# A change to a kernel

A Trainium2 kernel in Tile for eight cores. Each change is traced through the code before it is run; then its result is given, and at the end why.

## The inputs

From the reference program:

~~~python
kernel_name = 'mk_seq_postln_d1_jaxref_r8_f10af3'
~~~

The reference program's inputs, by name, type and shape, before any split over the cores:

~~~text
L0_attn_x: bfloat16 [4, 512, 128]
L0_attn_W_qkv: bfloat16 [384, 128]
L0_attn_W_out: bfloat16 [128, 128]
L0_ffn_gate_w: bfloat16 [64, 128]
L0_ffn_gate_bias: bfloat16 [64]
L0_ffn_Wg: bfloat16 [64, 88, 128]
L0_ffn_Wu: bfloat16 [64, 88, 128]
L0_ffn_Wd: bfloat16 [64, 128, 88]
L0_ffn_Sg: bfloat16 [176, 128]
L0_ffn_Su: bfloat16 [176, 128]
L0_ffn_Sd: bfloat16 [128, 176]
~~~

## The kernel

This version passes the check below.

~~~python
import numpy as np
import ml_dtypes
import concourse.bass as bass
from concourse import mybir
F32 = mybir.dt.float32
BF = mybir.dt.bfloat16
F16 = mybir.dt.float16
ACT = mybir.ActivationFunctionType
ALU = mybir.AluOpType
CORES = ("core_a", "core_b", "hbm")
SC = 0.0625
DEN_MIN = 1e-6 * (8.0 ** 0.5) * SC
def input_shard_spec():
    return {
        "L0_attn_x": (("core_a", "core_b"), None, None),
        "L0_ffn_Wg": (CORES, None, None),
        "L0_ffn_Wu": (CORES, None, None),
        "L0_ffn_Wd": (CORES, None, None),
        "L0_ffn_Sg": (CORES, None),
        "L0_ffn_Su": (CORES, None),
        "L0_ffn_Sd": (None, CORES),
    }
def _tables():
    p = np.arange(128)
    causal = (p[:, None] <= p[None, :]) * SC
    head = (p[:, None] // 8 == np.arange(16)[None, :]) * SC
    blk = np.repeat(head[:, :, None], 9, axis=2).reshape(128, 144)
    jm = (p[:, None] // 8 % 4 == np.arange(4)[None, :]).astype(np.float32)
    fl = np.tile(np.array([[0.0, 1.0]], np.float32), (128, 1))
    c32 = np.concatenate([jm, fl], axis=1).astype(np.float32)
    tab = np.concatenate([causal.astype(np.float16), blk.astype(np.float16),
                          np.ascontiguousarray(c32).view(np.float16)], axis=1)
    e2 = np.zeros((65, 8, 128))
    for c in range(8):
        for r in range(120):
            e2[8 * c + r % 8, c, r] = 1.0
        e2[64, c, 120:] = 1.0
    return np.ascontiguousarray(tab), e2.reshape(65, 1024).astype(ml_dtypes.bfloat16)
def kernel(tc, ins, outs):
    nc = tc.nc
    PE, DVE, ACTE, POOL, SP = nc.tensor, nc.vector, nc.scalar, nc.gpsimd, nc.sync
    ins = {k: v[tuple(slice(None) for _ in v.shape)] for k, v in ins.items()}
    out = outs[0][:, :, :]
    tab_np, e2_np = _tables()
    tab_d = nc.inline_tensor(tab_np, "ctab")
    e2_d = nc.inline_tensor(e2_np, "e2tab")
    x_d = ins["L0_attn_x"]
    from contextlib import ExitStack
    with ExitStack() as es:
        cst = es.enter_context(tc.sbuf_pool(name="cst", bufs=1))
        wk = es.enter_context(tc.sbuf_pool(name="wk", bufs=1))
        rot = es.enter_context(tc.sbuf_pool(name="rot", bufs=6))
        ps = es.enter_context(tc.psum_pool(name="ps", bufs=7))
        pacc = es.enter_context(tc.psum_pool(name="pacc", bufs=1))
        def bank(dt=F32):
            return ps.tile([128, 512 if dt == F32 else 1024], dt, name="bank", tag="bank")
        wA = wk.tile([128, 8, 768], BF, name="wA")
        wB = wk.tile([128, 8, 768], BF, name="wB")
        wD = wk.tile([128, 8, 768], BF, name="wD")
        every = wk.tile([128, 8, 256], BF, name="every")
        cc = es.enter_context(tc.collective(replica_groups=[list(range(8))],
                                            shared_outs=[wA[:], wD[:], wB[:], every[:]], sems=4))
        es.enter_context(tc.manual_schedule())
        def send(k, dst, src):
            n = cc.remote_dma_broadcast_einops(dst[:], src, remote_sem=cc.sems[k], repeat="R p f -> S p R f")
            cc.wait_inc(cc.sems[k], n, acquire=[dst[:]])
        xs = wk.tile([128, 4, 128], BF, name="xs")
        wq = wk.tile([128, 3, 128], BF, name="wq")
        natG = wk.tile([128, 768], BF, name="natG")
        natU = wk.tile([128, 768], BF, name="natU")
        natD = wk.tile([128, 768], BF, name="natD")
        tab = cst.tile([128, 284], F16, name="tab")
        wo = wk.tile([128, 128], BF, name="wo")
        gw = wk.tile([64, 128], BF, name="gw")
        gbias = cst.tile([128, 64], BF, name="gbias")
        e2 = cst.tile([65, 8, 128], BF, name="e2")
        SP.dma_start(out=xs[:], in_=x_d[0].rearrange("(p c) e -> p c e", p=128))
        ACTE.dma_start(out=wq[:], in_=ins["L0_attn_W_qkv"].rearrange("(s o) e -> o s e", o=128))
        DVE.memset(natG[96:128, :], 0.0)
        DVE.memset(natU[96:128, :], 0.0)
        DVE.memset(natD[:], 0.0)
        gu = []
        for nat, w, s in ((natG, "L0_ffn_Wg", "L0_ffn_Sg"), (natU, "L0_ffn_Wu", "L0_ffn_Su")):
            W = ins[w].rearrange("e i h -> e (i h)")
            S = ins[s].rearrange("i h -> (i h)")
            gu.append([(nat[0:112, :], W[:, 0:14 * 768].rearrange("e (i f) -> i e f", i=14)),
                       (nat[112:120, 0:512], W[:, 14 * 768:88 * 128]),
                       (nat[120:123, :], S[0:3 * 768].rearrange("(r f) -> r f", r=3)),
                       (nat[123:124, 0:512], S[3 * 768:22 * 128].rearrange("(r f) -> r f", r=1))])
        def ld(eng, w, k):
            eng.dma_start(out=gu[w][k][0], in_=gu[w][k][1])
        ld(ACTE, 1, 0)
        ACTE.preload_act_table(ACT.Exp)
        ld(SP, 0, 0)
        SP.dma_start(out=tab[:], in_=tab_d[:, :])
        ld(SP, 0, 1)
        ld(SP, 1, 1)
        for w in range(2):
            for k in (2, 3):
                ld(SP, w, k)
        SP.dma_start(out=wo[:], in_=ins["L0_attn_W_out"])
        SP.dma_start(out=gw[:], in_=ins["L0_ffn_gate_w"])
        SP.dma_start(out=gbias[:], in_=ins["L0_ffn_gate_bias"].partition_broadcast(128))
        SP.dma_start(out=e2[:], in_=e2_d[:, :].rearrange("k (c r) -> k c r", c=8))
        idb = cst.tile([128, 128], BF, name="idb")
        idh = cst.tile([128, 128], F16, name="idh")
        idf = cst.tile([128, 128], F32, name="idf")
        neg = cst.tile([128, 128], BF, name="neg")
        def ident(t):
            POOL.memset(t[:], 0.0)
            POOL.affine_select(out=t[:], in_=t[:], compare_op=ALU.not_equal, fill=1.0,
                               base=0, pattern=[[-1, 128]], channel_multiplier=1)
        ident(idb)
        nD = natD[:].rearrange("h (e i) -> h e i", e=8)
        POOL.dma_start(out=nD[:, :, 0:88], in_=ins["L0_ffn_Wd"].rearrange("e h i -> h e i"))
        POOL.dma_start(out=nD[:, 0:3, 90:96], in_=ins["L0_ffn_Sd"][:, 0:18].rearrange("h (r t) -> h r t", t=6))
        POOL.dma_start(out=nD[:, 3, 90:94], in_=ins["L0_ffn_Sd"][:, 18:22])
        POOL.memset(neg[:], 0.0)
        POOL.affine_select(out=neg[:], in_=neg[:], compare_op=ALU.is_ge, fill=-1.0e30,
                           base=0, pattern=[[1, 128]], channel_multiplier=-1)
        POOL.tensor_copy(idh[:], idb[:])
        ident(idf)
        ones = cst.tile([1, 128], BF, name="ones")
        mone = cst.tile([128, 1], F32, name="mone")
        V = wk.tile([128, 4, 16, 9], F16, name="V")
        DVE.memset(ones[:], 1.0)
        DVE.memset(mone[:], -1.0)
        DVE.memset(V[:, :, :, 8:9], 1.0)
        one512 = ones[:].unsqueeze(1).to_broadcast([1, 4, 128])
        one256 = ones[:].unsqueeze(1).to_broadcast([1, 2, 128])
        half_dv = DVE.partition_id() % 2
        wqT = wk.tile([128, 384], BF, name="wqT")
        pb = bank(BF)
        for c in range(4):
            PE.transpose(pb[:, c * 128:(c + 1) * 128], xs[:, c, :], idb[:])
        pbt = pb[:, 0:512].rearrange("p (c t) -> p t c", c=4)
        xo = wk.tile([128, 256], BF, name="xo")
        xp = wk.tile([128, 256], BF, name="xp")
        DVE.tensor_copy(xo[:].rearrange("p (t c) -> p t c", c=4), pbt[:, bass.ds(half_dv * 64, 64), :])
        DVE.tensor_copy(xp[:].rearrange("p (t c) -> p t c", c=4), pbt[:, 0:64, :])
        pb = bank(BF)
        for c in range(3):
            PE.transpose(pb[:, c * 128:(c + 1) * 128], wq[:, c, :], idb[:])
        ACTE.copy(wqT[:], pb[:, 0:384])
        own = xo[:]
        pqk = bank()
        PE.matmul(pqk[:].rearrange("p (a b) -> p a b", b=128), lhsT=ones[:], rhs=one512, start=True, stop=False,
                  skip_group_check=True)
        PE.matmul(pqk[:, 0:256], lhsT=wqT[:, 0:128], rhs=own, start=False, stop=False, skip_group_check=True)
        PE.matmul(pqk[:, 256:512], lhsT=wqT[:, 128:256], rhs=own, start=False, stop=True, skip_group_check=True)
        qkT = wk.tile([128, 512], F16, name="qkT")
        eqk = wk.tile([128, 512], F32, name="eqk")
        ACTE.activation(eqk[:], pqk[:], ACT.Exp, bias=mone[:])
        DVE.scalar_tensor_tensor(qkT[:], eqk[:], 1.0, pqk[:], op0=ALU.min, op1=ALU.max)
        jm = tab[:, 272:280].bitcast(F32)
        fl = tab[:, 280:284].bitcast(F32)
        qx = wk.tile([128, 4, 256], F16, name="qx")
        for j in range(4):
            if j < 2:
                DVE.tensor_scalar(qx[:, j, :], qkT[:, 0:256], jm[:, j:j + 1], None, op0=ALU.mult)
            else:
                ACTE.activation(qx[:, j, :], qkT[:, 0:256], ACT.Copy, scale=jm[:, j:j + 1])
        K = wk.tile([128, 4, 128], F16, name="K")
        for g in (1, 0):
            pkv = bank()
            for c in range(2):
                lt = (xp, xo)[g][:, c * 128:(c + 1) * 128]
                PE.matmul(pkv[:, c * 256:(c + 1) * 256], lhsT=lt, rhs=wqT[:, 128:384], start=(c == 0), stop=False,
                          skip_group_check=True)
                PE.matmul(pkv[:, c * 256:c * 256 + 128], lhsT=ones[:], rhs=ones[:],
                          start=False, stop=(c == 1), skip_group_check=True)
            pv = pkv[:].rearrange("p (c s d) -> p c s d", c=2, s=2)
            ek = rot.tile([128, 2, 128], F32, name="ek")
            ACTE.activation(ek[:], pv[:, :, 0, :], ACT.Exp, bias=mone[:])
            DVE.scalar_tensor_tensor(K[:, 2 * g:2 * g + 2, :], ek[:], 1.0, pv[:, :, 0, :], op0=ALU.min, op1=ALU.max)
            ACTE.copy(V[:, 2 * g:2 * g + 2, :, 0:8], pv[:, :, 1, :].rearrange("p c (h d) -> p c h d", h=16))
        mines = [wk.tile([128, 768], BF, name=f"mine{k}") for k in range(3)]
        def wtrans(w, nat):
            pb = bank(BF)
            for t in range(6):
                if w < 2:
                    src = nat[:, t * 128:(t + 1) * 128]
                else:
                    src = natP[:, t, :]
                PE.transpose(pb[:, t * 128:(t + 1) * 128], src, idb[:])
            return pb
        att = [wk.tile([128, 4, 4, 128], F16, name=f"att{c}") for c in range(2)]
        causal4 = tab[:, 0:128].unsqueeze(1).to_broadcast([128, 4, 128])
        neg4 = neg[:].unsqueeze(1).to_broadcast([128, 4, 128])
        sbanks = {}
        def premask(c, r):
            pa = bank()
            PE.matmul(pa[:].rearrange("p (j l) -> p j l", j=4), lhsT=idb[:], rhs=neg4, start=True, stop=False)
            sbanks[c, r] = pa
        def scores(c, r):
            on_act = (c, r) in sbanks
            pa = sbanks[c, r] if on_act else bank()
            pa3 = pa[:].rearrange("p (j l) -> p j l", j=4)
            PE.matmul(pa3, lhsT=qkT[32 * r:32 * r + 32, 256 + c * 128:256 + (c + 1) * 128],
                      rhs=qx[32 * r:32 * r + 32, :, c * 128:(c + 1) * 128], start=not on_act, stop=True)
            if on_act:
                ACTE.activation(att[c][:, r], pa3, ACT.Relu, scale=SC)
            else:
                DVE.tensor_tensor(att[c][:, r], pa3, causal4, op=ALU.mult)
        natP = wk.tile([128, 6, 128], BF, name="natP")
        for a in (0, 3):
            POOL.tensor_copy(natP[:, a:a + 3, :].rearrange("h t (i e) -> h t i e", e=8),
                             natD[:].rearrange("h (e i t) -> h t i e", e=8, t=6)[:, a:a + 3])
        premask(0, 1)
        premask(0, 3)
        pG = wtrans(0, natG)
        scores(0, 0)
        scores(0, 1)
        scores(0, 2)
        scores(0, 3)
        pU = wtrans(1, natU)
        ACTE.copy(mines[0][:, 0:384], pG[:, 0:384])
        DVE.tensor_copy(mines[0][:, 384:768], pU[:, 0:384])
        send(0, wA, mines[0][:])
        premask(1, 1)
        premask(1, 3)
        scores(1, 0)
        scores(1, 1)
        pD = wtrans(2, natD)
        DVE.tensor_copy(mines[1][:], pD[:, 0:768])
        send(1, wD, mines[1][:])
        scores(1, 2)
        scores(1, 3)
        ACTE.copy(mines[2][:, 0:384], pG[:, 384:768])
        ACTE.copy(mines[2][:, 384:768], pU[:, 384:768])
        send(2, wB, mines[2][:])
        flag = cst.tile([128, 1], F32, name="flag")
        DVE.tensor_copy(flag[:], fl[:, bass.ds(half_dv, 1)])
        smask = cst.tile([128, 288], F16, name="smask")
        DVE.tensor_scalar(smask[:, 0:144], tab[:, 128:272], flag[:], None, op0=ALU.mult)
        DVE.tensor_copy(smask[:, 144:288], tab[:, 128:272])
        pS = bank()
        Vf = V[:].rearrange("p c h d -> p c (h d)")
        PE.matmul(pS[:, 0:144], lhsT=K[:, 0, :], rhs=Vf[:, 0, :], start=True, stop=False, skip_group_check=True)
        PE.matmul(pS[:, 0:144], lhsT=K[:, 1, :], rhs=Vf[:, 1, :], start=False, stop=False, skip_group_check=True)
        PE.matmul(pS[:, 144:288], lhsT=K[:, 2, :], rhs=Vf[:, 2, :], start=False, stop=True, skip_group_check=True)
        S = wk.tile([128, 288], F16, name="S")
        DVE.tensor_tensor(S[:], pS[:, 0:288], smask[:], op=ALU.mult)
        pb = bank(BF)
        PE.transpose(pb[:, 0:128], wo[:], idb[:])
        PE.transpose(pb[:, 128:192], gw[:], idb[0:64, 0:64])
        woT = wk.tile([128, 128], F16, name="woT")
        gwT = wk.tile([128, 64], F32, name="gwT")
        ACTE.copy(woT[:], pb[:, 0:128])
        ACTE.copy(gwT[:], pb[:, 128:192])
        pn = bank()
        for c in range(2):
            qc = qkT[:, c * 128:(c + 1) * 128]
            po = pn[:, c * 144:(c + 1) * 144]
            PE.matmul(po, lhsT=qc, rhs=S[:, 0:144], start=(c == 0), stop=False, skip_group_check=True)
            if c == 1:
                PE.matmul(po, lhsT=qc, rhs=S[:, 144:288], start=False, stop=False, skip_group_check=True)
            for h in range(16):
                PE.matmul(po[:, h * 9:(h + 1) * 9], lhsT=att[c][:, h // 4, h % 4, :], rhs=V[:, 2 + c, h, :],
                          start=False, stop=(h == 15 and c == 1), skip_group_check=True)
        py = bank()
        for c in range(2):
            PE.matmul(py[:, c * 128:(c + 1) * 128], lhsT=xo[:, c * 128:(c + 1) * 128], rhs=idb[:],
                      start=(c == 0), stop=False, skip_group_check=True)
        ACTE.preload_act_table(ACT.Silu)
        pnv = pn[:, 0:288].rearrange("p (g d) -> p g d", d=9)
        rden = wk.tile([128, 32], F32, name="rden")
        DVE.tensor_scalar(rden[:], pnv[:, :, 8], DEN_MIN, None, op0=ALU.max)
        DVE.reciprocal(rden[:], rden[:])
        ao = wk.tile([128, 2, 128], F16, name="ao")
        DVE.tensor_tensor(ao[:].rearrange("p c (h d) -> p (c h) d", d=8), pnv[:, :, 0:8],
                          rden[:].unsqueeze(2).to_broadcast([128, 32, 8]), op=ALU.mult)
        pb = ps.tile([128, 1024], F16, name="bank16", tag="bank")
        for c in range(2):
            PE.transpose(pb[:, c * 128:(c + 1) * 128], ao[:, c, :], idh[:])
        aoT = wk.tile([128, 256], F16, name="aoT")
        DVE.tensor_copy(aoT[:], pb[:, 0:256])
        for c in range(2):
            PE.matmul(py[:, c * 128:(c + 1) * 128], lhsT=aoT[:, c * 128:(c + 1) * 128], rhs=woT[:],
                      start=False, stop=(c == 1), skip_group_check=True)
        mhalf = cst.tile([128, 2], F32, name="mhalf")
        POOL.memset(mhalf[:], -0.5)
        def layernorm(y, dst, nm):
            st = wk.tile([128, 2, 6], F32, name=nm + "st")
            mv = wk.tile([128, 2, 2], F32, name=nm + "mv")
            for c in range(2):
                DVE.bn_stats(st[:, c, :], y[c])
            for c in range(2):
                DVE.bn_aggr(mv[:, c, :], st[:, c, :])
            rs = wk.tile([128, 2], F32, name=nm + "rs")
            DVE.tensor_scalar(rs[:], mv[:, :, 1], 1e-5, None, op0=ALU.add)
            POOL.tensor_tensor(rs[:], rs[:], mhalf[:], op=ALU.pow)
            for c in range(2):
                DVE.tensor_scalar(dst[:, c, :], y[c], mv[:, c, 0:1], rs[:, c:c + 1],
                                  op0=ALU.subtract, op1=ALU.mult)
        x1 = wk.tile([128, 2, 128], F32, name="x1")
        layernorm([py[:, 0:128], py[:, 128:256]], x1, "n1")
        pf = bank()
        for c in range(2):
            PE.transpose(pf[:, c * 128:(c + 1) * 128], x1[:, c, :], idf[:])
        xb = wk.tile([128, 256], BF, name="xb")
        xf = wk.tile([128, 256], F32, name="xf")
        ACTE.copy(xb[:], pf[:, 0:256])
        DVE.tensor_copy(xf[:], pf[:, 0:256])
        pO = pacc.tile([128, 256], F32, name="pO")
        pairs = []
        for buf in (wA, wB):
            tl = [(c, t) for c in range(8) for t in range(3)]
            for k in range(0, 24, 2):
                pairs.append((buf[:].rearrange("p c (w t r) -> p c w t r", w=2, t=3), tl[k:k + 2],
                              0 if buf is wA else 3))
        n = len(pairs)
        ms = wk.tile([128, n, 512], BF, name="ms")
        rwx = wk.tile([128, 8, 256], BF, name="rwx")
        gu_banks = {}
        def gu_mm(i):
            W, tl, tb = pairs[i]
            pg, pu = bank(), bank()
            for w, pp in ((0, pg), (1, pu)):
                for k, (c, t) in enumerate(tl):
                    PE.matmul(pp[:, k * 256:(k + 1) * 256], lhsT=W[:, c, w, t, :], rhs=xb[:], start=True, stop=True)
            gu_banks[i] = (pg, pu)
        def act_part(i, evac):
            pg, pu = gu_banks[i]
            s = rot.tile([128, 512], BF, name="s")
            ACTE.activation(s[:], pg[:], ACT.Silu)
            u = pu
            if evac:
                u = rot.tile([128, 512], BF, name="u")
                ACTE.copy(u[:], pu[:])
            gu_banks[i] = (s, u)
        def mul_part(i, eng):
            s, u = gu_banks.pop(i)
            eng.tensor_tensor(ms[:, i, :], s[:], u[:], op=ALU.mult)
        hs = {}
        def hh_part(i, eng):
            W, tl, tb = pairs[i]
            c0, c1 = tl[0][0], tl[1][0]
            hh = rot.tile([128, 2, 256], BF, name="hh")
            r2 = rwx[:, c0, :].unsqueeze(1).to_broadcast([128, 2, 256]) if c0 == c1 else rwx[:, c0:c1 + 1, :]
            eng.tensor_tensor(hh[:], ms[:, i, :].rearrange("p (k t) -> p k t", k=2), r2, op=ALU.mult)
            hs[i] = hh
        def down(i):
            W, tl, tb = pairs[i]
            hh = hs.pop(i)
            for k, (c, t) in enumerate(tl):
                hv = hh[:, k, :].rearrange("p (t b) -> p b t", b=2)
                for b in range(2):
                    PE.matmul(pO[:, b * 128:(b + 1) * 128], lhsT=hv[:, b, :], rhs=wD[:, c, (tb + t) * 128:(tb + t + 1) * 128],
                              start=False, stop=(i == n - 1 and k == 1 and b == 1), skip_group_check=True)
        pl = bank()
        sc = wk.tile([128, 2, 64], F32, name="sc")
        th = wk.tile([128, 2, 64], F32, name="th")
        gb2 = cst.tile([128, 64], F32, name="gb2")
        sf = wk.tile([128, 2, 64], F32, name="sf")
        m8 = wk.tile([128, 16, 8], F32, name="m8")
        gs = wk.tile([128, 2, 8], F32, name="gs")
        g8 = wk.tile([128, 2, 8], F32, name="g8")
        gr = wk.tile([128, 2, 8], F32, name="gr")
        mk = wk.tile([128, 2, 64], F32, name="mk")
        t8 = wk.tile([128, 2, 8], F32, name="t8")
        tr = wk.tile([128, 2, 64], F32, name="tr")
        sel = wk.tile([128, 2, 64], F32, name="sel")
        ws = wk.tile([128, 2], F32, name="ws")
        rw = wk.tile([128, 2, 64], BF, name="rw")
        rwT = wk.tile([65, 256], BF, name="rwT")
        POOL.memset(rwT[64:65, :], 1.0)
        sfg = sf[:].rearrange("p c (g e) -> p (c g) e", e=8)
        def r_router():
            for c in range(2):
                PE.matmul(pl[:, c * 64:(c + 1) * 64], lhsT=xf[:, c * 128:(c + 1) * 128], rhs=gwT[:],
                          start=True, stop=True)
            for b in range(2):
                PE.matmul(pO[:, b * 128:(b + 1) * 128], lhsT=xf[:].rearrange("p (t b) -> p b t", b=2)[:, b, :],
                          rhs=idf[:], start=(b == 0), stop=False, skip_group_check=True)
            ACTE.activation(th[:], pl[:, 0:128].rearrange("p (c e) -> p c e", c=2), ACT.Tanh, scale=0.5)
        def r0():
            DVE.tensor_scalar(sc[:], th[:], 0.5, 0.5, op0=ALU.mult, op1=ALU.add)
            DVE.tensor_tensor(sf[:], sc[:], gbias[:].unsqueeze(1).to_broadcast([128, 2, 64]), op=ALU.add)
        def r1():
            for g in range(16):
                DVE.max(out=m8[:, g, :], in_=sfg[:, g, :])
        def r2():
            DVE.tensor_tensor(gs[:].rearrange("p c g -> p (c g)"), m8[:, :, 0], m8[:, :, 1], op=ALU.add)
        def r3():
            for c in range(2):
                DVE.max(out=g8[:, c, :], in_=gs[:, c, :])
        def r4():
            DVE.memset(g8[:, :, 4:8], -3.0e38)
            for c in range(2):
                DVE.match_replace(out=gr[:, c, :], in_to_replace=g8[:, c, :], in_values=gs[:, c, :],
                                  imm_value=-1.0e38)
        def r5():
            DVE.scalar_tensor_tensor(mk[:].rearrange("p c (g e) -> p (c g) e", e=8),
                                     gr[:].rearrange("p c g -> p (c g)").unsqueeze(2).to_broadcast([128, 16, 8]),
                                     -1.0e38, sfg, op0=ALU.is_equal, op1=ALU.mult)
        def r6():
            for c in range(2):
                DVE.max(out=t8[:, c, :], in_=mk[:, c, :])
        def r7():
            for c in range(2):
                DVE.match_replace(out=tr[:, c, :], in_to_replace=t8[:, c, :], in_values=mk[:, c, :],
                                  imm_value=-1.0e38)
        def r8():
            for c in range(2):
                DVE.scalar_tensor_tensor(sel[:, c, :], tr[:, c, :], -1.0e38, sc[:, c, :], op0=ALU.is_equal,
                                         op1=ALU.mult, accum_out=ws[:, c:c + 1])
        def r9():
            DVE.tensor_scalar(ws[:], ws[:], 1e-20, None, op0=ALU.add)
        def r10():
            DVE.reciprocal(ws[:], ws[:])
        def r11():
            for c in range(2):
                DVE.tensor_scalar(rw[:, c, :], sel[:, c, :], ws[:, c:c + 1], 2.5, op0=ALU.mult, op1=ALU.mult)
        def r12():
            pb = bank(BF)
            for c in range(2):
                PE.transpose(pb[0:64, c * 128:(c + 1) * 128], rw[:, c, :], idb[:])
            DVE.tensor_copy(rwT[0:64, :], pb[0:64, 0:256])
        def r13(q):
            pe = bank()
            for k in range(2):
                PE.matmul(pe[:, k * 256:(k + 1) * 256], lhsT=e2[:, 2 * q + k, :], rhs=rwT[:], start=True, stop=True)
            (ACTE.copy if q % 2 else DVE.tensor_copy)(rwx[:, 2 * q:2 * q + 2, :].rearrange("p c t -> p (c t)"), pe[:])
        EARLY = 9
        gu_mm(0)
        r_router()
        act_part(0, True)
        mul_part(0, POOL)
        steps = {1: [r0, r1], 2: [r2, r3, r4], 3: [r5, r6], 4: [r7, r8], 5: [r9, r10], 6: [r11]}
        for i in range(1, EARLY):
            gu_mm(i)
            if i == 7:
                r12()
            y = i < 6
            act_part(i, y)
            for f in steps.get(i, []):
                f()
            mul_part(i, POOL if y else DVE)
        for q in range(4):
            r13(q)
        done, sent, have = 0, 0, EARLY
        def hh_some(k):
            nonlocal done
            for _ in range(k):
                if done < have:
                    hh_part(done, POOL if done % 3 == 2 else DVE)
                    done += 1
        hh_some(1)
        for i in range(EARLY, n):
            gu_mm(i)
            while sent < done - 1:
                down(sent)
                sent += 1
            act_part(i, i % 2 == 0)
            hh_some(1)
            mul_part(i, DVE)
            have = i + 1
            hh_some(1 if i % 3 else 0)
        while done < n:
            hh_some(2)
            while sent < done - 1:
                down(sent)
                sent += 1
        while sent < n:
            down(sent)
            sent += 1
        fin = wk.tile([128, 2, 128], BF, name="fin")
        layernorm([pO[:, 0:128], pO[:, 128:256]], fin, "n2")
        send(3, every, fin[:].rearrange("p c e -> p (c e)"))
        of = out.rearrange("b t e -> (b t) e").rearrange("(r p b) e -> p r (b e)", r=8, b=2)
        SP.dma_start(out=of, in_=every[:])
~~~

## The check

Each version is built for the chip and then run in the instruction-level simulator with its race detector on. The run must end, and the outputs must be finite and agree with the reference within bounds. A version can fail by a data race, a semaphore race, a deadlock, NaN or inf, wrong values, a read of memory that it has not written, or a refusal by the build. The simulator fills memory that was never written with NaN and refuses most reads of bytes that still belong to an earlier tile. Tile gives a tile its slot at its first write; tiles of one tag take their slots in the order in which the code first writes them, while other ready work may be reordered; a deadlock over slots is found when the kernel is built.

## Change 1, to the kernel above

~~~diff
--- before.py
+++ after.py
@@ -75,7 +75,9 @@
         gbias = cst.tile([128, 64], BF, name="gbias")
         e2 = cst.tile([65, 8, 128], BF, name="e2")
         SP.dma_start(out=xs[:], in_=x_d[0].rearrange("(p c) e -> p c e", p=128))
-        ACTE.dma_start(out=wq[:], in_=ins["L0_attn_W_qkv"].rearrange("(s o) e -> o s e", o=128))
+        ACTE.dma_start(out=wq[:], in_=ins["L0_attn_W_qkv"].rearrange("(o s) e -> o s e", o=128))
+        warm = cst.tile([128, 512], BF, name="warm")
+        DVE.memset(warm[:], 0.0)
         DVE.memset(natG[96:128, :], 0.0)
         DVE.memset(natU[96:128, :], 0.0)
         DVE.memset(natD[:], 0.0)
@@ -111,13 +113,13 @@
             POOL.affine_select(out=t[:], in_=t[:], compare_op=ALU.not_equal, fill=1.0,
                                base=0, pattern=[[-1, 128]], channel_multiplier=1)
         ident(idb)
+        POOL.memset(neg[:], 0.0)
+        POOL.affine_select(out=neg[:], in_=neg[:], compare_op=ALU.is_ge, fill=-1.0e30,
+                           base=0, pattern=[[1, 128]], channel_multiplier=-1)
         nD = natD[:].rearrange("h (e i) -> h e i", e=8)
         POOL.dma_start(out=nD[:, :, 0:88], in_=ins["L0_ffn_Wd"].rearrange("e h i -> h e i"))
         POOL.dma_start(out=nD[:, 0:3, 90:96], in_=ins["L0_ffn_Sd"][:, 0:18].rearrange("h (r t) -> h r t", t=6))
         POOL.dma_start(out=nD[:, 3, 90:94], in_=ins["L0_ffn_Sd"][:, 18:22])
-        POOL.memset(neg[:], 0.0)
-        POOL.affine_select(out=neg[:], in_=neg[:], compare_op=ALU.is_ge, fill=-1.0e30,
-                           base=0, pattern=[[1, 128]], channel_multiplier=-1)
         POOL.tensor_copy(idh[:], idb[:])
         ident(idf)
         ones = cst.tile([1, 128], BF, name="ones")
@@ -126,49 +128,68 @@
         DVE.memset(ones[:], 1.0)
         DVE.memset(mone[:], -1.0)
         DVE.memset(V[:, :, :, 8:9], 1.0)
-        one512 = ones[:].unsqueeze(1).to_broadcast([1, 4, 128])
-        one256 = ones[:].unsqueeze(1).to_broadcast([1, 2, 128])
         half_dv = DVE.partition_id() % 2
+        pO = pacc.tile([128, 512], F32, name="pO")
+        def fill(k, w=512):
+            for _ in range(k):
+                PE.matmul(pO[:, 0:w], lhsT=warm[:, 0:128], rhs=warm[:, 0:w], start=True, stop=True)
+        fill(4)
+        pqk = bank()
+        PE.matmul(pqk[:].rearrange("p (a b) -> p a b", b=128), lhsT=ones[:],
+                  rhs=ones[:].unsqueeze(1).to_broadcast([1, 4, 128]), start=True, stop=False, skip_group_check=True)
+        pkvs = {}
+        for g in (1, 0):
+            pkvs[g] = bank()
+            PE.matmul(pkvs[g][:].rearrange("p (c s d) -> p c s d", c=2, s=2)[:, :, 0, :], lhsT=ones[:],
+                      rhs=ones[:].unsqueeze(1).to_broadcast([1, 2, 128]), start=True, stop=False,
+                      skip_group_check=True)
         wqT = wk.tile([128, 384], BF, name="wqT")
+        xo = wk.tile([128, 256], BF, name="xo")
+        xp = wk.tile([128, 256], BF, name="xp")
         pb = bank(BF)
         for c in range(4):
             PE.transpose(pb[:, c * 128:(c + 1) * 128], xs[:, c, :], idb[:])
         pbt = pb[:, 0:512].rearrange("p (c t) -> p t c", c=4)
-        xo = wk.tile([128, 256], BF, name="xo")
-        xp = wk.tile([128, 256], BF, name="xp")
         DVE.tensor_copy(xo[:].rearrange("p (t c) -> p t c", c=4), pbt[:, bass.ds(half_dv * 64, 64), :])
         DVE.tensor_copy(xp[:].rearrange("p (t c) -> p t c", c=4), pbt[:, 0:64, :])
         pb = bank(BF)
         for c in range(3):
             PE.transpose(pb[:, c * 128:(c + 1) * 128], wq[:, c, :], idb[:])
-        ACTE.copy(wqT[:], pb[:, 0:384])
-        own = xo[:]
-        pqk = bank()
-        PE.matmul(pqk[:].rearrange("p (a b) -> p a b", b=128), lhsT=ones[:], rhs=one512, start=True, stop=False,
-                  skip_group_check=True)
-        PE.matmul(pqk[:, 0:256], lhsT=wqT[:, 0:128], rhs=own, start=False, stop=False, skip_group_check=True)
-        PE.matmul(pqk[:, 256:512], lhsT=wqT[:, 128:256], rhs=own, start=False, stop=True, skip_group_check=True)
+        ACTE.copy(wqT[:].rearrange("p (o s) -> p o s", s=3), pb[:, 0:384].rearrange("p (s o) -> p o s", s=3))
+        neg4 = neg[:].unsqueeze(1).to_broadcast([128, 4, 128])
+        sbanks = {}
+        def premask(c, r):
+            pa = bank()
+            PE.matmul(pa[:].rearrange("p (j l) -> p j l", j=4), lhsT=idb[:], rhs=neg4, start=True, stop=False)
+            sbanks[c, r] = pa
+        premask(0, 1)
+        premask(0, 3)
+        PE.matmul(pqk[:, 0:256], lhsT=wqT[:, 0:128], rhs=xo[:], start=False, stop=False, skip_group_check=True)
+        PE.matmul(pqk[:, 256:512], lhsT=wqT[:, 128:256], rhs=xo[:], start=False, stop=True, skip_group_check=True)
         qkT = wk.tile([128, 512], F16, name="qkT")
         eqk = wk.tile([128, 512], F32, name="eqk")
-        ACTE.activation(eqk[:], pqk[:], ACT.Exp, bias=mone[:])
-        DVE.scalar_tensor_tensor(qkT[:], eqk[:], 1.0, pqk[:], op0=ALU.min, op1=ALU.max)
+        flag = cst.tile([128, 1], F32, name="flag")
+        smask = cst.tile([128, 288], F16, name="smask")
         jm = tab[:, 272:280].bitcast(F32)
         fl = tab[:, 280:284].bitcast(F32)
+        DVE.tensor_copy(flag[:], fl[:, bass.ds(half_dv, 1)])
+        DVE.tensor_scalar(smask[:, 0:144], tab[:, 128:272], flag[:], None, op0=ALU.mult)
+        DVE.tensor_copy(smask[:, 144:288], tab[:, 128:272])
         qx = wk.tile([128, 4, 256], F16, name="qx")
-        for j in range(4):
-            if j < 2:
-                DVE.tensor_scalar(qx[:, j, :], qkT[:, 0:256], jm[:, j:j + 1], None, op0=ALU.mult)
-            else:
-                ACTE.activation(qx[:, j, :], qkT[:, 0:256], ACT.Copy, scale=jm[:, j:j + 1])
         K = wk.tile([128, 4, 128], F16, name="K")
+        for h in range(2):
+            hv = slice(h * 256, h * 256 + 256)
+            ACTE.activation(eqk[:, hv], pqk[:, hv], ACT.Exp, bias=mone[:])
+            DVE.scalar_tensor_tensor(qkT[:, hv], eqk[:, hv], 1.0, pqk[:, hv], op0=ALU.min, op1=ALU.max)
+            if h == 0:
+                for j in range(4):
+                    DVE.tensor_scalar(qx[:, j, :], qkT[:, 0:256], jm[:, j:j + 1], None, op0=ALU.mult)
         for g in (1, 0):
-            pkv = bank()
+            pkv = pkvs[g]
             for c in range(2):
                 lt = (xp, xo)[g][:, c * 128:(c + 1) * 128]
-                PE.matmul(pkv[:, c * 256:(c + 1) * 256], lhsT=lt, rhs=wqT[:, 128:384], start=(c == 0), stop=False,
+                PE.matmul(pkv[:, c * 256:(c + 1) * 256], lhsT=lt, rhs=wqT[:, 128:384], start=False, stop=(c == 1),
                           skip_group_check=True)
-                PE.matmul(pkv[:, c * 256:c * 256 + 128], lhsT=ones[:], rhs=ones[:],
-                          start=False, stop=(c == 1), skip_group_check=True)
             pv = pkv[:].rearrange("p (c s d) -> p c s d", c=2, s=2)
             ek = rot.tile([128, 2, 128], F32, name="ek")
             ACTE.activation(ek[:], pv[:, :, 0, :], ACT.Exp, bias=mone[:])
@@ -186,19 +207,18 @@
             return pb
         att = [wk.tile([128, 4, 4, 128], F16, name=f"att{c}") for c in range(2)]
         causal4 = tab[:, 0:128].unsqueeze(1).to_broadcast([128, 4, 128])
-        neg4 = neg[:].unsqueeze(1).to_broadcast([128, 4, 128])
-        sbanks = {}
-        def premask(c, r):
-            pa = bank()
-            PE.matmul(pa[:].rearrange("p (j l) -> p j l", j=4), lhsT=idb[:], rhs=neg4, start=True, stop=False)
-            sbanks[c, r] = pa
-        def scores(c, r):
-            on_act = (c, r) in sbanks
-            pa = sbanks[c, r] if on_act else bank()
-            pa3 = pa[:].rearrange("p (j l) -> p j l", j=4)
-            PE.matmul(pa3, lhsT=qkT[32 * r:32 * r + 32, 256 + c * 128:256 + (c + 1) * 128],
-                      rhs=qx[32 * r:32 * r + 32, :, c * 128:(c + 1) * 128], start=not on_act, stop=True)
-            if on_act:
+        def scores(c):
+            pas = {}
+            for r in range(4):
+                on_act = (c, r) in sbanks
+                pas[r] = sbanks[c, r] if on_act else bank()
+                PE.matmul(pas[r][:].rearrange("p (j l) -> p j l", j=4),
+                          lhsT=qkT[32 * r:32 * r + 32, 256 + c * 128:256 + (c + 1) * 128],
+                          rhs=qx[32 * r:32 * r + 32, :, c * 128:(c + 1) * 128], start=not on_act, stop=True)
+            return pas
+        def mask(c, r, pas):
+            pa3 = pas[r][:].rearrange("p (j l) -> p j l", j=4)
+            if (c, r) in sbanks:
                 ACTE.activation(att[c][:, r], pa3, ACT.Relu, scale=SC)
             else:
                 DVE.tensor_tensor(att[c][:, r], pa3, causal4, op=ALU.mult)
@@ -206,34 +226,14 @@
         for a in (0, 3):
             POOL.tensor_copy(natP[:, a:a + 3, :].rearrange("h t (i e) -> h t i e", e=8),
                              natD[:].rearrange("h (e i t) -> h t i e", e=8, t=6)[:, a:a + 3])
-        premask(0, 1)
-        premask(0, 3)
+        pa0 = scores(0)
         pG = wtrans(0, natG)
-        scores(0, 0)
-        scores(0, 1)
-        scores(0, 2)
-        scores(0, 3)
         pU = wtrans(1, natU)
+        for r in range(4):
+            mask(0, r, pa0)
         ACTE.copy(mines[0][:, 0:384], pG[:, 0:384])
         DVE.tensor_copy(mines[0][:, 384:768], pU[:, 0:384])
         send(0, wA, mines[0][:])
-        premask(1, 1)
-        premask(1, 3)
-        scores(1, 0)
-        scores(1, 1)
-        pD = wtrans(2, natD)
-        DVE.tensor_copy(mines[1][:], pD[:, 0:768])
-        send(1, wD, mines[1][:])
-        scores(1, 2)
-        scores(1, 3)
-        ACTE.copy(mines[2][:, 0:384], pG[:, 384:768])
-        ACTE.copy(mines[2][:, 384:768], pU[:, 384:768])
-        send(2, wB, mines[2][:])
-        flag = cst.tile([128, 1], F32, name="flag")
-        DVE.tensor_copy(flag[:], fl[:, bass.ds(half_dv, 1)])
-        smask = cst.tile([128, 288], F16, name="smask")
-        DVE.tensor_scalar(smask[:, 0:144], tab[:, 128:272], flag[:], None, op0=ALU.mult)
-        DVE.tensor_copy(smask[:, 144:288], tab[:, 128:272])
         pS = bank()
         Vf = V[:].rearrange("p c h d -> p c (h d)")
         PE.matmul(pS[:, 0:144], lhsT=K[:, 0, :], rhs=Vf[:, 0, :], start=True, stop=False, skip_group_check=True)
@@ -241,71 +241,92 @@
         PE.matmul(pS[:, 144:288], lhsT=K[:, 2, :], rhs=Vf[:, 2, :], start=False, stop=True, skip_group_check=True)
         S = wk.tile([128, 288], F16, name="S")
         DVE.tensor_tensor(S[:], pS[:, 0:288], smask[:], op=ALU.mult)
-        pb = bank(BF)
-        PE.transpose(pb[:, 0:128], wo[:], idb[:])
-        PE.transpose(pb[:, 128:192], gw[:], idb[0:64, 0:64])
-        woT = wk.tile([128, 128], F16, name="woT")
-        gwT = wk.tile([128, 64], F32, name="gwT")
-        ACTE.copy(woT[:], pb[:, 0:128])
-        ACTE.copy(gwT[:], pb[:, 128:192])
-        pn = bank()
-        for c in range(2):
+        premask(1, 1)
+        premask(1, 3)
+        pa1 = scores(1)
+        for r in range(4):
+            mask(1, r, pa1)
+        pD = wtrans(2, natD)
+        def numer(c):
+            pn = bank()
+            po = pn[:, 0:144]
             qc = qkT[:, c * 128:(c + 1) * 128]
-            po = pn[:, c * 144:(c + 1) * 144]
-            PE.matmul(po, lhsT=qc, rhs=S[:, 0:144], start=(c == 0), stop=False, skip_group_check=True)
+            PE.matmul(po, lhsT=qc, rhs=S[:, 0:144], start=True, stop=False, skip_group_check=True)
             if c == 1:
                 PE.matmul(po, lhsT=qc, rhs=S[:, 144:288], start=False, stop=False, skip_group_check=True)
             for h in range(16):
                 PE.matmul(po[:, h * 9:(h + 1) * 9], lhsT=att[c][:, h // 4, h % 4, :], rhs=V[:, 2 + c, h, :],
-                          start=False, stop=(h == 15 and c == 1), skip_group_check=True)
-        py = bank()
-        for c in range(2):
-            PE.matmul(py[:, c * 128:(c + 1) * 128], lhsT=xo[:, c * 128:(c + 1) * 128], rhs=idb[:],
-                      start=(c == 0), stop=False, skip_group_check=True)
-        ACTE.preload_act_table(ACT.Silu)
-        pnv = pn[:, 0:288].rearrange("p (g d) -> p g d", d=9)
-        rden = wk.tile([128, 32], F32, name="rden")
-        DVE.tensor_scalar(rden[:], pnv[:, :, 8], DEN_MIN, None, op0=ALU.max)
-        DVE.reciprocal(rden[:], rden[:])
+                          start=False, stop=(h == 15), skip_group_check=True)
+            return po.rearrange("p (h d) -> p h d", d=9)
+        rden = wk.tile([128, 2, 16], F32, name="rden")
         ao = wk.tile([128, 2, 128], F16, name="ao")
-        DVE.tensor_tensor(ao[:].rearrange("p c (h d) -> p (c h) d", d=8), pnv[:, :, 0:8],
-                          rden[:].unsqueeze(2).to_broadcast([128, 32, 8]), op=ALU.mult)
-        pb = ps.tile([128, 1024], F16, name="bank16", tag="bank")
-        for c in range(2):
-            PE.transpose(pb[:, c * 128:(c + 1) * 128], ao[:, c, :], idh[:])
-        aoT = wk.tile([128, 256], F16, name="aoT")
-        DVE.tensor_copy(aoT[:], pb[:, 0:256])
-        for c in range(2):
-            PE.matmul(py[:, c * 128:(c + 1) * 128], lhsT=aoT[:, c * 128:(c + 1) * 128], rhs=woT[:],
-                      start=False, stop=(c == 1), skip_group_check=True)
+        aoT = wk.tile([128, 2, 128], F16, name="aoT")
+        woT = wk.tile([128, 128], F16, name="woT")
+        gwT = wk.tile([128, 64], F32, name="gwT")
+        x1 = wk.tile([128, 2, 128], F32, name="x1")
+        xb = wk.tile([128, 256], BF, name="xb")
+        xf = wk.tile([128, 256], F32, name="xf")
         mhalf = cst.tile([128, 2], F32, name="mhalf")
         POOL.memset(mhalf[:], -0.5)
-        def layernorm(y, dst, nm):
-            st = wk.tile([128, 2, 6], F32, name=nm + "st")
-            mv = wk.tile([128, 2, 2], F32, name=nm + "mv")
-            for c in range(2):
+        def normalise(c, pn):
+            DVE.tensor_scalar(rden[:, c], pn[:, :, 8], DEN_MIN, None, op0=ALU.max)
+            DVE.reciprocal(rden[:, c], rden[:, c])
+            DVE.tensor_tensor(ao[:, c].rearrange("p (h d) -> p h d", d=8), pn[:, :, 0:8],
+                              rden[:, c].unsqueeze(2).to_broadcast([128, 16, 8]), op=ALU.mult)
+        def out_proj(c):
+            pb = ps.tile([128, 1024], F16, name="bank16", tag="bank")
+            PE.transpose(pb[:, 0:128], ao[:, c, :], idh[:])
+            (ACTE.copy if c == 0 else DVE.tensor_copy)(aoT[:, c], pb[:, 0:128])
+            py = bank()
+            PE.matmul(py[:, 0:128], lhsT=xo[:, c * 128:(c + 1) * 128], rhs=idb[:], start=True, stop=False)
+            fill(1)
+            PE.matmul(py[:, 0:128], lhsT=aoT[:, c], rhs=woT[:], start=False, stop=True)
+            return py[:, 0:128]
+        def ln_stats(y, nm, w=1):
+            st = wk.tile([128, w, 6], F32, name=nm + "st")
+            mv = wk.tile([128, w, 2], F32, name=nm + "mv")
+            rs = wk.tile([128, w], F32, name=nm + "rs")
+            for c in range(w):
                 DVE.bn_stats(st[:, c, :], y[c])
-            for c in range(2):
+            for c in range(w):
                 DVE.bn_aggr(mv[:, c, :], st[:, c, :])
-            rs = wk.tile([128, 2], F32, name=nm + "rs")
             DVE.tensor_scalar(rs[:], mv[:, :, 1], 1e-5, None, op0=ALU.add)
-            POOL.tensor_tensor(rs[:], rs[:], mhalf[:], op=ALU.pow)
-            for c in range(2):
-                DVE.tensor_scalar(dst[:, c, :], y[c], mv[:, c, 0:1], rs[:, c:c + 1],
-                                  op0=ALU.subtract, op1=ALU.mult)
-        x1 = wk.tile([128, 2, 128], F32, name="x1")
-        layernorm([py[:, 0:128], py[:, 128:256]], x1, "n1")
-        pf = bank()
+            POOL.tensor_tensor(rs[:], rs[:], mhalf[:, 0:w], op=ALU.pow)
+            return mv, rs
+        def ln_apply(dst, y, mv, rs, c):
+            DVE.tensor_scalar(dst, y, mv[:, c, 0:1], rs[:, c:c + 1], op0=ALU.subtract, op1=ALU.mult)
+        pn0 = numer(0)
+        pb = bank(BF)
+        PE.transpose(pb[:, 0:128], wo[:], idb[:])
+        PE.transpose(pb[:, 128:192], gw[:], idb[0:64, 0:64])
+        ACTE.copy(woT[:], pb[:, 0:128])
+        ACTE.copy(mines[1][:], pD[:, 0:768])
+        send(1, wD, mines[1][:])
+        normalise(0, pn0)
+        pn1 = numer(1)
+        normalise(1, pn1)
+        py0 = out_proj(0)
+        l0 = ln_stats([py0], "n1a")
+        py1 = out_proj(1)
+        ACTE.copy(mines[2][:, 0:384], pG[:, 384:768])
+        ACTE.copy(mines[2][:, 384:768], pU[:, 384:768])
+        send(2, wB, mines[2][:])
+        ACTE.copy(gwT[:], pb[:, 128:192])
+        ACTE.preload_act_table(ACT.Silu)
+        l1 = ln_stats([py1], "n1b")
+        ln_apply(x1[:, 0, :], py0, *l0, 0)
+        ln_apply(x1[:, 1, :], py1, *l1, 0)
+        fill(5)
         for c in range(2):
-            PE.transpose(pf[:, c * 128:(c + 1) * 128], x1[:, c, :], idf[:])
-        xb = wk.tile([128, 256], BF, name="xb")
-        xf = wk.tile([128, 256], F32, name="xf")
-        ACTE.copy(xb[:], pf[:, 0:256])
-        DVE.tensor_copy(xf[:], pf[:, 0:256])
-        pO = pacc.tile([128, 256], F32, name="pO")
+            cv = slice(c * 128, (c + 1) * 128)
+            pf = bank()
+            PE.transpose(pf[:, 0:128], x1[:, c, :], idf[:])
+            ACTE.copy(xb[:, cv], pf[:, 0:128])
+            DVE.tensor_copy(xf[:, cv], pf[:, 0:128])
+            fill(2)
         pairs = []
         for buf in (wA, wB):
-            tl = [(c, t) for c in range(8) for t in range(3)]
+            tl = [(c, t) for t in range(3) for c in range(8)]
             for k in range(0, 24, 2):
                 pairs.append((buf[:].rearrange("p c (w t r) -> p c w t r", w=2, t=3), tl[k:k + 2],
                               0 if buf is wA else 3))
@@ -333,21 +354,28 @@
             s, u = gu_banks.pop(i)
             eng.tensor_tensor(ms[:, i, :], s[:], u[:], op=ALU.mult)
         hs = {}
-        def hh_part(i, eng):
-            W, tl, tb = pairs[i]
-            c0, c1 = tl[0][0], tl[1][0]
-            hh = rot.tile([128, 2, 256], BF, name="hh")
-            r2 = rwx[:, c0, :].unsqueeze(1).to_broadcast([128, 2, 256]) if c0 == c1 else rwx[:, c0:c1 + 1, :]
-            eng.tensor_tensor(hh[:], ms[:, i, :].rearrange("p (k t) -> p k t", k=2), r2, op=ALU.mult)
-            hs[i] = hh
-        def down(i):
+        def hh_quad(q, eng):
+            c0 = pairs[2 * q][1][0][0]
+            hh = rot.tile([128, 4, 256], BF, name="hh")
+            eng.tensor_tensor(hh[:], ms[:, 2 * q:2 * q + 2, :].rearrange("p i (k t) -> p (i k) t", k=2),
+                              rwx[:, c0:c0 + 4, :], op=ALU.mult)
+            hs[2 * q] = hh[:, 0:2, :]
+            hs[2 * q + 1] = hh[:, 2:4, :]
+        def hh_pair(i, eng):
+            c0 = pairs[i][1][0][0]
+            hh = rot.tile([128, 4, 256], BF, name="hh")
+            eng.tensor_tensor(hh[:, 0:2, :], ms[:, i, :].rearrange("p (k t) -> p k t", k=2), rwx[:, c0:c0 + 2, :],
+                              op=ALU.mult)
+            hs[i] = hh[:, 0:2, :]
+        def down(i, last=False):
             W, tl, tb = pairs[i]
             hh = hs.pop(i)
             for k, (c, t) in enumerate(tl):
                 hv = hh[:, k, :].rearrange("p (t b) -> p b t", b=2)
                 for b in range(2):
-                    PE.matmul(pO[:, b * 128:(b + 1) * 128], lhsT=hv[:, b, :], rhs=wD[:, c, (tb + t) * 128:(tb + t + 1) * 128],
-                              start=False, stop=(i == n - 1 and k == 1 and b == 1), skip_group_check=True)
+                    PE.matmul(pO[:, b * 128:(b + 1) * 128], lhsT=hv[:, b, :],
+                              rhs=wD[:, c, (tb + t) * 128:(tb + t + 1) * 128],
+                              start=False, stop=(last and k == 1 and b == 1), skip_group_check=True)
         pl = bank()
         sc = wk.tile([128, 2, 64], F32, name="sc")
         th = wk.tile([128, 2, 64], F32, name="th")
@@ -422,51 +450,71 @@
             for k in range(2):
                 PE.matmul(pe[:, k * 256:(k + 1) * 256], lhsT=e2[:, 2 * q + k, :], rhs=rwT[:], start=True, stop=True)
             (ACTE.copy if q % 2 else DVE.tensor_copy)(rwx[:, 2 * q:2 * q + 2, :].rearrange("p c t -> p (c t)"), pe[:])
-        EARLY = 9
         gu_mm(0)
+        gu_mm(1)
         r_router()
         act_part(0, True)
         mul_part(0, POOL)
-        steps = {1: [r0, r1], 2: [r2, r3, r4], 3: [r5, r6], 4: [r7, r8], 5: [r9, r10], 6: [r11]}
-        for i in range(1, EARLY):
-            gu_mm(i)
-            if i == 7:
-                r12()
-            y = i < 6
-            act_part(i, y)
-            for f in steps.get(i, []):
+        steps = {0: [r0], 1: [r1, r2], 2: [r3, r4], 3: [r5, r6, r7], 4: [r8, r9, r10], 5: [r11]}
+        for f in steps[0]:
+            f()
+        for i in range(1, 6):
+            gu_mm(i + 1)
+            act_part(i, True)
+            mul_part(i, POOL)
+            for f in steps[i]:
                 f()
-            mul_part(i, POOL if y else DVE)
+        gu_mm(7)
+        act_part(6, False)
+        mul_part(6, DVE)
+        r12()
+        act_part(7, False)
         for q in range(4):
             r13(q)
-        done, sent, have = 0, 0, EARLY
-        def hh_some(k):
-            nonlocal done
-            for _ in range(k):
-                if done < have:
-                    hh_part(done, POOL if done % 3 == 2 else DVE)
-                    done += 1
-        hh_some(1)
-        for i in range(EARLY, n):
-            gu_mm(i)
-            while sent < done - 1:
-                down(sent)
-                sent += 1
-            act_part(i, i % 2 == 0)
-            hh_some(1)
-            mul_part(i, DVE)
-            have = i + 1
-            hh_some(1 if i % 3 else 0)
-        while done < n:
-            hh_some(2)
-            while sent < done - 1:
-                down(sent)
-                sent += 1
-        while sent < n:
-            down(sent)
-            sent += 1
+        mul_part(7, DVE)
+        dve_q = [0, 1, 3, 4, 6, 7, 9, 10]
+        pool_q = [2, 5, 8]
+        ready = []
+        hh_quad(dve_q[0], DVE)
+        ready.append(dve_q.pop(0))
+        hh_quad(pool_q.pop(0), POOL)
+        late = [2]
+        for qd in range(4, 12):
+            for i in (2 * qd, 2 * qd + 1):
+                y = i % 2 == 0 and qd != 11
+                gu_mm(i)
+                act_part(i, y)
+            now, ready = ready, []
+            for q in now:
+                down(2 * q)
+                down(2 * q + 1)
+            mul_part(2 * qd, DVE)
+            mul_part(2 * qd + 1, DVE)
+            if dve_q:
+                hh_quad(dve_q[0], DVE)
+                ready.append(dve_q.pop(0))
+            if qd % 2 == 1:
+                ready += late
+                late = []
+                if pool_q and pool_q[0] <= qd:
+                    hh_quad(pool_q[0], POOL)
+                    late.append(pool_q.pop(0))
+        hh_pair(22, DVE)
+        for q in ready:
+            down(2 * q)
+            down(2 * q + 1)
+        hh_pair(23, DVE)
+        for q in late:
+            down(2 * q)
+            down(2 * q + 1)
+        assert not dve_q and not pool_q
+        down(22)
+        down(23, last=True)
         fin = wk.tile([128, 2, 128], BF, name="fin")
-        layernorm([pO[:, 0:128], pO[:, 128:256]], fin, "n2")
+        yo = [pO[:, 0:128], pO[:, 128:256]]
+        l2 = ln_stats(yo, "n2", 2)
+        for c in range(2):
+            ln_apply(fin[:, c, :], yo[c], *l2, c)
         send(3, every, fin[:].rearrange("p c e -> p (c e)"))
         of = out.rearrange("b t e -> (b t) e").rearrange("(r p b) e -> p r (b e)", r=8, b=2)
         SP.dma_start(out=of, in_=every[:])
~~~

### Trace

1. Hunks in order.
 - `wq` load becomes "(o s) e -> o s e". `warm` [128,512] BF is added and memset on DVE. The `neg` memset and select move ahead of the POOL DMAs.
 - `pO` becomes [128,512] F32, made early. `fill` writes it. `pqk` and `pkvs` get their ones-matmuls first. `wqT` is copied with a permutation. `premask(0,1)` and `premask(0,3)` move up.
 - `flag` and `smask` move up. Exp and the min/max run per half of `pqk`. All four `qx` go to DVE.
 - `scores(c)` and `mask` are split. `pS` precedes the c=1 scores. `numer`, `normalise`, `out_proj`, `ln_stats` and `ln_apply` work per c. The copies for sends 1 and 2 move.
 - Tile pairs are ordered t-major. `hh` becomes [128,4,256]. The tail schedule is rewritten.

2. Weight permutation. Partition o of `wq` now holds row 3o+s at index s. The transposes give `pb[e, s*128+o]` = W[3o+s, e]. The copy writes `"p (o s) -> p o s"` from `"p (s o) -> p o s"`, so `wqT[:, 3o+s]` receives W[3o+s]. Column j is row j, so the slices 0:128 and 128:384 keep their meaning.

3. Does the early ones-matmul lose its value or spoil V? In `pkvs[g]` it starts with `start=True` on `[:, :, 0, :]`, columns 0..127 and 256..383. This clears the bank's bits and sets them on those columns. The later matmuls use `start=False` on c*256..c*256+255, so K columns add 1 and V columns, whose bits are clear, are overwritten. The Trainium skill's PSUM page states exactly this rule per column. Nothing else has `start=True` in that bank meanwhile. `pqk` starts over all 512 columns, then both halves add.

4. Do the fills destroy the accumulator? All `fill` calls (4, two of 1, 5, two of 2) are traced before `r_router`, on the same engine. `r_router` writes `pO[:, 0:128]` with `start=(b == 0)`, which clears the bank; b=1 finds clear bits at 128:256 and overwrites. `warm` is zeroed before `fill(4)`. `fill(1)` inside a `py` group is in another bank. The downs cover only 0:256, the columns read at the end.

5. Slots of tag "bank", seven in all.
 - First writes: pqk, pkvs[1], pkvs[0], xs pb, wq pb, premask(0,1), premask(0,3). All seven are used. `scores(0)` needs two, and the xs and wq buffers have their copies before it in the code. The `pqk` matmuls need only those copies.
 - pG takes pqk's slot, pU and pS those of pkvs, all with earlier readers.
 - At `scores(1)`: pG, pU, pS, two premasks and two fresh banks make 7; `mask(0, r)` freed the older four. pD takes pS's slot after `S`.
 - Then pn0, pb for wo and gw, and pn1 sit with pG, pU, pD: 6 after the c=1 masks. In `out_proj(1)`: pG, pU, pb, py0, bank16, py1, at most 6 once pn0 and pn1 are normalised.
 - Could ACT close a cycle, since pG and pU are released only by the `mines[2]` copies? Before those ACT runs woT, `mines[1]` and `aoT[:, 0]`, whose PE producers need none of those slots. `aoT[:, 1]` is on DVE. No cycle.

6. Names. `out_proj` and `wtrans` have a local `pb`, so `ACTE.copy(gwT[:], pb[:, 128:192])` reads the wo/gw bank. `natP`, `neg4`, `fl` and `sbanks` are all bound before use. `smask` comes after `flag`, after the `tab` load. `ln_stats` names n1a, n1b and n2 are distinct, so with bufs=1 the second `mv` need not wait for the slot of the first, which `ln_apply` still reads.

7. In the half loop, ACT reads `pqk[:, 256:512]` while DVE may read `pqk[:, 0:256]`: is that a bank conflict? The Trainium skill says that even two reads on one bank and quadrant collide. Tile serializes two engines on one bank within a tensor, and both accesses name the tile `pqk`; the same tracking covers `xb`/`xf` reading `pf`. The four score rows use four separate banks, so row tiles do not meet there.

8. Router stage. gu_mm(0), gu_mm(1) and `pl` take 5 banks, and gu_mm(2) makes 7 with no release needed. Steps 0..5 list r0 through r11 in order. `mul_part(i, POOL)` for i=0..5 has `evac` True, so POOL reads SBUF only; 6 and 7 go to DVE with one PSUM operand. During r13 there are pu7, the r12 bank and up to four pe banks, with pg7 released by Silu: 6. The pe copies precede `mul_part(7, DVE)` on DVE and need only PE.

9. Quads. Pairs per buffer hold 24 (c,t), t-major, so quad q holds four consecutive c at one t: c0 is 0 or 4. `rwx[:, c0:c0 + 4, :]` stays within 8. Pair 22 is elements 20,21 of wB: c=4,5, t=2.

10. Tail run. Before the loop: DVE 0, POOL 2, late=[2].
 - qd=4: down 0, hh 1.
 - qd=5: down 1, hh 3, ready [3,2], POOL 5 (pairs 10,11 just multiplied).
 - qd=6: down 3,2, hh 4.
 - qd=7: down 4, hh 6, ready [6,5]; 8<=7 fails.
 - qd=8: down 6,5, hh 7.
 - qd=9: down 7, hh 9 (pairs 18,19 just done), POOL 8, late=[8].
 - qd=10: down 9, hh 10.
 - qd=11: down 10, ready [8].
 - After: pair 22, down 8, pair 23, then downs 22 and 23 with `last=True`.
 Every pair 0..23 occurs once, after its `ms` write, and the assert holds.

11. `hh` slots: order 0,2,1,3,5,4,6,7,9,8,10,22,23 over six buffers. The seventh, quad 6 at qd=7, follows down 0 at qd=4; later ones likewise follow freed tiles. Each qd uses four gu banks with multiplies before the next qd, and the only PSUM kept across them is `u` of odd i, read by DVE earlier in code than its successor needs. No wait points forward.

12. Sends keep one semaphore each and the order 0,1,2,3. Each source is written by ACT or DVE before its send, and no path to `mines[2]` passes through the POOL pow, so a blocking POOL wait would not cycle. The body of the send helper in the collective library is not printed. Space grows by 1 KiB for `warm` and 6 KiB for `hh`, small against a total near 145 KiB.

13. Weighing. The riskiest new access is the K/V bank opened early on only half its columns; `start=False` over cleared bits closes it. The slot rotation with pG and pU long held peaks at 7 without a forward wait. No fault is found; a pass is forecast.

Verdict before the run: it passes the check (chance of passing: 85 in 100).

### Result

The version passed the check.

## Why change 1 passed

A near version read memory that it had not written, or went out of bounds:

~~~text
concourse.bass_interp.WorkerFailure: Worker process crashed during simulation: 8 (exit code 1)
Worker 8 raised RuntimeError: Attempt to read data for sbuf tensor ms_414 (id: 61) accessed memory that's partially uninitialized
~~~

From that version to this one:

~~~diff
--- before.py
+++ after.py
@@ -490,8 +490,8 @@
                 down(2 * q + 1)
             mul_part(2 * qd, DVE)
+            mul_part(2 * qd + 1, DVE)
             if dve_q:
                 hh_quad(dve_q[0], DVE)
                 ready.append(dve_q.pop(0))
-            mul_part(2 * qd + 1, DVE)
             if qd % 2 == 1:
                 ready += late
~~~

The easiest place to break is the tail loop, where `hh_quad(q, eng)` reads both pairs of a quad, `ms[:, 2 * q:2 * q + 2, :]`, so both must have been multiplied earlier.

The DVE list runs `[0, 1, 3, 4, 6, 7, 9, 10]`. Quad 0 is taken before the loop, then 1, 3, 4, 6, 7, 9 and 10 at qd=4 to 10. Up to qd=8 the quad is older than qd: quad 7 at qd=8 reads pairs 14 and 15. At qd=9 the list catches up. Quad 9 reads pairs 18 and 19, and pair 19 is written in that same trip by `mul_part(2 * qd + 1, DVE)`. Quad 10 at qd=10 needs pair 21 in the same way.

The near version put that call after `hh_quad(dve_q[0], DVE)`. By the code, quad 9 is then the first to read with only pair 18 written, which fits "partially uninitialized" on `ms_414`. The message names the tensor but not the trip, so qd=9 is likely.

Here both multiplies stand before the quad, so every byte read has a writer earlier in the code. The rule comes from the check's statement, borne out by the message: a tile read by a multiply such as the one in `hh_quad` must have been written. The POOL quads, 5 at qd=5 and 8 at qd=9, also follow both multiplies.

The trace in hindsight. Step 10 decided it: its run of the loop reaches "hh 9 (pairs 18,19 just done)", the trip on which the near version likely failed. It did not spell out quad 10, whose pairs 20 and 21 are also written in their own trip, but its sentence on every pair covers them.

Step 11 is false in "the only PSUM kept across them is `u` of odd i". With `y = i % 2 == 0 and qd != 11`, pair 22 keeps `u` in PSUM too, and the two `mul_part` calls end every such hold within the trip. The conclusion stands.

Step 12 rests on an unprinted library body. The pass settles for the simulator the doubts over slot rotation, early bank opening and sends; it shows nothing about a chip.

To carry over. When single products are batched into one wider read inside a software-pipelined loop, run the work list to the trip where its index equals the loop's, and check that every part of the wider read is written above it in that trip.
